# Routed-expert stage of the FFN: gate and up products computed with the intermediate dimension on partitions, and the PE transposes of the hidden tile removed

A Trainium2 kernel in raw Bass, reviewed for correctness before it was run.

## The reference

~~~python
import numpy as np
import jax
import jax.numpy as jnp
def _softmax(x, axis=-1):
    return jax.nn.softmax(x, axis=axis)
def _gelu(x):
    return jax.nn.gelu(x, approximate=True)
def _silu(x):
    return jax.nn.silu(x)
def _sigmoid(x):
    return jax.nn.sigmoid(x)
def _layernorm(x, axis=-1, eps=1e-05):
    m = jnp.mean(x, axis=axis, keepdims=True)
    v = jnp.var(x, axis=axis, keepdims=True)
    return (x - m) / jnp.sqrt(v + eps)
def _scatter_add(tgt, idx, src, axis=0):
    return tgt.at[idx].add(src)
def _segment_sum(src, seg, n):
    return jax.ops.segment_sum(src, seg, n)
kernel_name = 'mk_xattn_ffn_d1_seqx_r4_7ac368'
def setup_inputs(seed: int=0):
    np.random.seed(seed)
    _w = jnp.asarray
    def _rec_inputs():
        import jax
        import jax.numpy as jnp
        _rk = jax.random.key(seed)
        x = -0.0002928 + 1 * jax.random.normal(jax.random.fold_in(_rk, 1), (16, 256, 256), jnp.float32)
        _lenS = 256 - jax.random.randint(jax.random.fold_in(_rk, 7), (16,), 0, max(1, 256 // 4) + 1, jnp.int32)
        _lenS2 = 256 - jax.random.randint(jax.random.fold_in(_rk, 8), (16,), 0, max(1, 256 // 4) + 1, jnp.int32)
        _ctx_1024P = jax.random.normal(jax.random.fold_in(_rk, 11), (16, 16, 256), jnp.float32)
        _ctx_1024c = jax.random.dirichlet(jax.random.fold_in(_rk, 511), 0.3 * jnp.ones((16,), jnp.float32), (16, 256))
        _ctx_1024t = jnp.einsum('bsk,bkd->bsd', _ctx_1024c, _ctx_1024P)
        _ctx_1024t = _ctx_1024t * jax.lax.rsqrt(jnp.mean(jnp.square(_ctx_1024t)) + 1e-12) * 0.953939
        ctx_1024 = -1.39393e-06 + 0.999914 * (_ctx_1024t + 0.3 * jax.random.normal(jax.random.fold_in(_rk, 611), (16, 256, 256), jnp.float32))
        _validS = jnp.arange(256)[None, :] < _lenS[:, None]
        _validS2 = jnp.arange(256)[None, :] < _lenS2[:, None]
        _causal = jnp.tril(jnp.ones((256, 256), dtype=bool))
        mask_1x1xSxS2_ik0 = jnp.where(jnp.broadcast_to(_validS2[0:1, None, None, :], (1, 1, 256, 256)), 0, 1).astype(jnp.int32)
        return (x, ctx_1024, mask_1x1xSxS2_ik0)
    x, ctx_1024, mask_1x1xSxS2_ik0 = _rec_inputs()
    def _L0_xattn_setup():
        import jax, jax.numpy as jnp
        import numpy as np
        B, T, D, H = (2, 512, 256, 16)
        DK = D // H
        key = jax.random.key(seed)
        ks = jax.random.split(key, 12)
        s = 1.0 / np.sqrt(D)
        inp = {'Q': jax.random.normal(ks[0], (B, T, D), jnp.float32), 'K': jax.random.normal(ks[1], (B, T, D), jnp.float32), 'V': jax.random.normal(ks[2], (B, T, D), jnp.float32), 'mask': jnp.tril(jnp.ones((T, T), jnp.int32))[None, None], 'Wq_w': jax.random.normal(ks[3], (D, D), jnp.float32) * s, 'Wq_b': jax.random.normal(ks[4], (D,), jnp.float32) * s, 'Wk_w': jax.random.normal(ks[5], (D, D), jnp.float32) * s, 'Wk_b': jax.random.normal(ks[6], (D,), jnp.float32) * s, 'Wv_w': jax.random.normal(ks[7], (D, D), jnp.float32) * s, 'Wv_b': jax.random.normal(ks[8], (D,), jnp.float32) * s, 'Wo_w': jax.random.normal(ks[9], (D, D), jnp.float32) * s, 'Wo_b': jax.random.normal(ks[10], (D,), jnp.float32) * s}
        return inp
    _L0_xattn_all = _L0_xattn_setup()
    _L0_xattn_in = {k: v for k, v in _L0_xattn_all.items() if k in ('Wq_w', 'Wq_b', 'Wk_w', 'Wk_b', 'Wv_w', 'Wv_b', 'Wo_w', 'Wo_b')}
    del _L0_xattn_all
    def _L0_ffn_setup():
        import jax, jax.numpy as jnp
        import numpy as np
        HIDDEN_SIZE = 256
        NUM_EXPERTS = 8
        MOE_INTERMEDIATE_SIZE = 352
        NUM_EXPERTS_PER_TOK = 2
        SHARED_EXPERT_INTERMEDIATE_SIZE = 704
        B, T = (2, 256)
        W_SCALE = 0.02
        key = jax.random.key(seed)
        ks = jax.random.split(key, 8)
        H, E, I, SI = (HIDDEN_SIZE, NUM_EXPERTS, MOE_INTERMEDIATE_SIZE, SHARED_EXPERT_INTERMEDIATE_SIZE)
        return {'x': jax.random.normal(ks[0], (B, T, H), jnp.float32), 'gate_w': jax.random.normal(ks[1], (E, H), jnp.float32) * W_SCALE, 'experts_gate_up': jax.random.normal(ks[2], (E, 2 * I, H), jnp.float32) * W_SCALE, 'experts_down': jax.random.normal(ks[3], (E, H, I), jnp.float32) * W_SCALE, 'shared_gate_w': jax.random.normal(ks[4], (SI, H), jnp.float32) * W_SCALE, 'shared_up_w': jax.random.normal(ks[5], (SI, H), jnp.float32) * W_SCALE, 'shared_down_w': jax.random.normal(ks[6], (H, SI), jnp.float32) * W_SCALE, 'shared_expert_gate_w': jax.random.normal(ks[7], (1, H), jnp.float32) * W_SCALE}
    _L0_ffn_all = _L0_ffn_setup()
    _L0_ffn_in = {k: v for k, v in _L0_ffn_all.items() if k in ('gate_w', 'experts_gate_up', 'experts_down', 'shared_gate_w', 'shared_up_w', 'shared_down_w', 'shared_expert_gate_w')}
    del _L0_ffn_all
    return {'x': x, 'ctx_1024': ctx_1024, 'mask_1x1xSxS2_ik0': mask_1x1xSxS2_ik0, 'L0_xattn_Wq_w': _L0_xattn_in['Wq_w'], 'L0_xattn_Wq_b': _L0_xattn_in['Wq_b'], 'L0_xattn_Wk_w': _L0_xattn_in['Wk_w'], 'L0_xattn_Wk_b': _L0_xattn_in['Wk_b'], 'L0_xattn_Wv_w': _L0_xattn_in['Wv_w'], 'L0_xattn_Wv_b': _L0_xattn_in['Wv_b'], 'L0_xattn_Wo_w': _L0_xattn_in['Wo_w'], 'L0_xattn_Wo_b': _L0_xattn_in['Wo_b'], 'L0_ffn_gate_w': _L0_ffn_in['gate_w'], 'L0_ffn_experts_gate_up': _L0_ffn_in['experts_gate_up'], 'L0_ffn_experts_down': _L0_ffn_in['experts_down'], 'L0_ffn_shared_gate_w': _L0_ffn_in['shared_gate_w'], 'L0_ffn_shared_up_w': _L0_ffn_in['shared_up_w'], 'L0_ffn_shared_down_w': _L0_ffn_in['shared_down_w'], 'L0_ffn_shared_expert_gate_w': _L0_ffn_in['shared_expert_gate_w']}
def reference(x, ctx_1024, mask_1x1xSxS2_ik0, L0_xattn_Wq_w, L0_xattn_Wq_b, L0_xattn_Wk_w, L0_xattn_Wk_b, L0_xattn_Wv_w, L0_xattn_Wv_b, L0_xattn_Wo_w, L0_xattn_Wo_b, L0_ffn_gate_w, L0_ffn_experts_gate_up, L0_ffn_experts_down, L0_ffn_shared_gate_w, L0_ffn_shared_up_w, L0_ffn_shared_down_w, L0_ffn_shared_expert_gate_w):
    import jax
    import jax.numpy as jnp
    def _L0_xattn_ref(Q, K, V, mask, Wq_w, Wq_b, Wk_w, Wk_b, Wv_w, Wv_b, Wo_w, Wo_b):
        import jax, jax.numpy as jnp
        import numpy as np
        B, T, D, H = (2, 512, 256, 16)
        DK = D // H
        b, tq, c = Q.shape
        tk = K.shape[1]
        q = (Q @ Wq_w + Wq_b).reshape(b, tq, H, DK).transpose(0, 2, 1, 3)
        k = (K @ Wk_w + Wk_b).reshape(b, tk, H, DK).transpose(0, 2, 1, 3)
        v = (V @ Wv_w + Wv_b).reshape(b, tk, H, DK).transpose(0, 2, 1, 3)
        scores = jnp.einsum('bhqd,bhkd->bhqk', q, k) / jnp.sqrt(jnp.float32(DK))
        scores = jnp.where(mask == 0, jnp.float32(-1000000000.0), scores)
        attn = jax.nn.softmax(scores, axis=-1)
        out = jnp.einsum('bhqk,bhkd->bhqd', attn, v)
        out = out.transpose(0, 2, 1, 3).reshape(b, tq, c)
        return out @ Wo_w + Wo_b
    def _L0_ffn_ref(x, gate_w, experts_gate_up, experts_down, shared_gate_w, shared_up_w, shared_down_w, shared_expert_gate_w):
        import jax, jax.numpy as jnp
        import numpy as np
        HIDDEN_SIZE = 256
        NUM_EXPERTS = 8
        MOE_INTERMEDIATE_SIZE = 352
        NUM_EXPERTS_PER_TOK = 2
        SHARED_EXPERT_INTERMEDIATE_SIZE = 704
        B, T = (2, 256)
        W_SCALE = 0.02
        Bx, Tx, H = x.shape
        E = gate_w.shape[0]
        I = experts_down.shape[2]
        x_flat = x.reshape(Bx * Tx, H)
        logits = x_flat @ gate_w.T
        scores = jax.nn.softmax(logits, axis=-1)
        _, topk_ids = jax.lax.top_k(scores, NUM_EXPERTS_PER_TOK)
        in_topk = jax.nn.one_hot(topk_ids, E, dtype=x.dtype).sum(axis=1)
        w = scores * in_topk
        gu = jnp.einsum('nh,eih->nei', x_flat, experts_gate_up)
        g, u = (gu[..., :I], gu[..., I:])
        h = jax.nn.silu(g) * u
        expert_out = jnp.einsum('nei,ehi->neh', h, experts_down)
        out = jnp.einsum('neh,ne->nh', expert_out, w)
        shared = jax.nn.silu(x_flat @ shared_gate_w.T) * (x_flat @ shared_up_w.T) @ shared_down_w.T
        shared_weight = jax.nn.sigmoid(x_flat @ shared_expert_gate_w.T)
        out = out + shared_weight * shared
        return out.reshape(Bx, Tx, H)
    x = x + _L0_xattn_ref(_layernorm(x, axis=-1), ctx_1024, ctx_1024, mask_1x1xSxS2_ik0, L0_xattn_Wq_w, L0_xattn_Wq_b, L0_xattn_Wk_w, L0_xattn_Wk_b, L0_xattn_Wv_w, L0_xattn_Wv_b, L0_xattn_Wo_w, L0_xattn_Wo_b)
    x = x + _L0_ffn_ref(_layernorm(x, axis=-1), L0_ffn_gate_w, L0_ffn_experts_gate_up, L0_ffn_experts_down, L0_ffn_shared_gate_w, L0_ffn_shared_up_w, L0_ffn_shared_down_w, L0_ffn_shared_expert_gate_w)
    return x
_drawn_inputs = setup_inputs
def setup_inputs(seed=0):
    import zlib
    import numpy as np
    out = dict(_drawn_inputs(seed))
    spreads = {}
    factors = {'L0_xattn_Wq_b': 4.012,
     'L0_xattn_Wk_b': 8.0,
     'L0_ffn_gate_w': 8.0,
     'L0_ffn_experts_gate_up': 8.0,
     'L0_ffn_experts_down': 8.0,
     'L0_ffn_shared_gate_w': 4.693,
     'L0_ffn_shared_up_w': 4.608,
     'L0_ffn_shared_down_w': 4.634,
     'L0_ffn_shared_expert_gate_w': 8.0}
    for name, (base, spread) in spreads.items():
        noise = np.random.default_rng([zlib.crc32(name.encode()), seed]).standard_normal(out[name].shape)
        drawn = base * np.exp(spread * noise) if base else spread * noise
        out[name] = jnp.asarray(drawn.astype(out[name].dtype))
    for name, factor in factors.items():
        out[name] = (out[name] * factor).astype(out[name].dtype)
    return out
~~~

## The kernel before

This version passed the check below.

Parts that the change does not touch are left out, as marked.

~~~python
import concourse.bass as bass
from concourse import mybir
from contextlib import ExitStack
FP32 = mybir.dt.float32
FP16 = mybir.dt.float16
BF16 = mybir.dt.bfloat16
INT32 = mybir.dt.int32
UINT32 = mybir.dt.uint32
ALU = mybir.AluOpType
ACT = mybir.ActivationFunctionType
AX = mybir.AxisListType
P = 128
D = 256
NB = 16
SEQ = 256
TOK = NB * SEQ
NT = TOK // P
TT = SEQ // P
DC = D // P
H = 16
DK = D // H
NP = H // 2
HG = 4
NE = 8
INTER = 352
NX = NE + 2
IC = [128, 128, 96]
FW = 2 * DC * INTER + len(IC) * D
NC = len(IC)
SHARED = 2 * INTER
TAIL = SHARED - 5 * P
SUP = [(0, 2 * NC), (DC * 2 * NC * P + NC * D, 2 * NC - 1)]
SDOWN = [DC * 2 * NC * P, 2 * FW - NC * D]
UP0 = DC * INTER
DOWN0 = 2 * DC * INTER
ROWS = 48
EPS = 1e-5
MASKED = 2.0 ** 30
SCALE = DK ** -0.5
BLK = 512
NBLK = TOK // BLK
BT = BLK // P
TOPK = 2
NTILE = TOPK * TOK // P + NE - 1
REGION = TOK + P
XROWS = NE * REGION
NG = NE + 1
FILL = 6
BEFORE = 7
CHUNK = 256
STEPS = [(blk, e) for blk in range(NBLK) for e in range(2)]
SW = 2 * 2 * FW
TERMS = ((0, 0), (1, 0), (0, 1))
QUARTERS = ((0, 0), (1, 1), (0, 1), (1, 0))
# ... lines 55 to 60 left out
def block_kernel(nc, x, ctx, mask, w_in, bias_in, w_o, ffn_in, gate_in, ident_in, consts_in, tri_in, out, qk_scratch,
                 m_scratch, den_scratch, hT_dram, sw_dram, expert_rows, sorted_out):
    with ExitStack() as life:
        sb = lambda stack, n, s, t: stack.enter_context(nc.sbuf_tensor(n, s, t))
        sem = lambda n: life.enter_context(nc.semaphore(n))
# ... lines 66 to 106 left out
        moe.ps_st = [life.enter_context(nc.psum_tensor(f"ps_st{i}", [P, 4 * SEQ], FP32)) for i in range(2)]
        moe.ps_o = life.enter_context(nc.psum_tensor("ps_o", [P, HG * SEQ], FP32))
        moe.ps_m = [life.enter_context(nc.psum_tensor(f"ps_m{i}", [P, 2 * SEQ], FP32)) for i in range(2)]
# ... lines 110 to 141 left out
def attention(nc, sb, sem, xr, fwh, fwl, ident, moe, x, ctx, mask, w_in, bias_in, w_o, ffn_in, gate_in, ident_in,
# ... lines 143 to 145 left out
    with ExitStack() as here:
        t = lambda n, s, d: sb(here, n, s, d)
        WA = 3 * DC * D + HG * D
        STAGE = FW // 2
# ... lines 150 to 204 left out
        WQ, WK, WV, WO = 0, DC * D, 2 * DC * D, 3 * DC * D
# ... lines 206 to 242 left out
        ITER = NB + 5
        LATE, AWAY = 1, 2
        LAG_S, LAG_T, LAG_V = 8, 20, 21
# ... lines 246 to 256 left out
        RING = ("mt", "rt", "xt", "ct", "q", "k", "v", "ht", "o", "rk")
# ... lines 258 to 295 left out
        EXTRA, EXTRA_FROM = len(halves) - NB + 1, 5
# ... lines 297 to 330 left out
        FROM, SKIP = 8 * NB + LAG_S, (143, 149, 155)
        filler = dict(zip((g for g in range(FROM, 8 * ITER) if g not in SKIP), queue))
        LAST_T = 8 * NB - 1 + LAG_T
# ... lines 334 to 356 left out
        def _(eng):
# ... lines 358 to 364 left out
            eng.dma_start(mi[:, :, :], mask.rearrange("(t p) k -> p t k", p=P)).then_inc(s_mi, 16)
            eng.dma_start(ident[:, :], ident_in).then_inc(s_id, 16)
            eng.dma_start(aw32[:, 0:WV], w_in[:, 0:WV]).then_inc(s_aw, 16)
            load_c(0)
# ... lines 369 to 393 left out
            for i in range(ITER):
# ... lines 395 to 406 left out
                if i < NB:
                    if i + 1 < NB:
                        load_c(i + 1)
                    for what, hl, s_lo, s_w in ((0, qhl, s_ql, s_qw), (1, khl, s_kl, s_kw)):
                        eng.wait_ge(s_lo, i + 1)
                        eng.dma_start(qk_scratch[i, what, :, :, :, :].rearrange("h l r t -> r h l t"),
                                      hl[:, :, :, :]).then_inc(s_w, 16)
                    if i == 0:
                        eng.wait_ge(s_const, 8)
# ... lines 416 to 553 left out
        def _(eng):
            def shared_activation(i, u):
                piece = filled(i, u)
                if piece and piece[0] == "up":
# ... lines 558 to 566 left out
                    if k >= paired:
                        rows = slice(P - TAIL, P) if merged(n, c) else slice(0, P)
                        eng.activation(gs[k % 2][rows, :], ps_g[side(k)][0:TAIL if merged(n, c) else P, :],
                                       ACT.Silu).then_inc(moe.f_si, 1)
                    elif merged(n, c):
                        eng.wait_ge(moe.f_hl, k - 1)
                        eng.activation(gs[k % 2][P - TAIL:, :], ps_g[side(k)][0:TAIL, :], ACT.Tanh, scale=0.5)
                        eng.activation(hf[k % 2][P - TAIL:, :], ps_g[side(k)][0:TAIL, :], ACT.Copy).then_inc(moe.f_si, 1)
                    else:
                        eng.activation(gs[k % 2][:, :], ps_g[side(k)][:, :], ACT.Tanh, scale=0.5).then_inc(moe.f_si, 1)
            eng.wait_ge(s_aw, 16)
            eng.activation(awh[:, 0:WV], aw32[:, 0:WV], ACT.Copy).then_inc(s_awh, 1)
# ... lines 579 to 581 left out
            for i in range(ITER):
                for u in range(8):
# ... lines 584 to 636 left out
                    if (i, u) == (0, 2):
# ... lines 638 to 646 left out
                        eng.wait_ge(s_id, 16)
                        eng.activation(identb[:, :], ident[:, :], ACT.Copy).then_inc(s_idb, 1)
                        eng.activation(identh[:, :], ident[:, :], ACT.Copy).then_inc(s_idb, 1)
                    _, st, pv = units(i, u)
                    if st:
# ... lines 652 to 660 left out
                    if piece:
# ... lines 662 to 667 left out
                        else:
                            eng.wait_ge(s_st, 8 * (NB - 1)) if n else eng.wait_ge(s_v, NB)
                        eng.activation(f_hi[n % 2][rows, c, :], hf[k % 2][rows, :], ACT.Copy).then_inc(moe.f_hh, 1)
                    if pv and pv[1] == 7:
                        b = pv[0]
# ... lines 673 to 706 left out
        def _(eng):
# ... lines 708 to 735 left out
            def shared_low(i, u):
                piece = taken(i, u, "up")
                if piece:
# ... lines 739 to 746 left out
                    low = f_hi[n % 2][0:TAIL, c, :] if merged(n, c) else f_lo[n % 2][:, c, :]
                    eng.tensor_tensor(low, hf[k % 2][rows, :], f_hi[n % 2][rows, c, :], ALU.subtract).then_inc(moe.f_hl, 1)
                piece = taken(i, u, "down")
                if piece:
# ... lines 751 to 803 left out
            for i in range(ITER):
                for u in range(8):
# ... lines 806 to 837 left out
                    for kind, b in uses(i, u):
# ... lines 839 to 878 left out
                        elif kind in ("q", "k"):
                            s_in, hl, s_out = (s_qh, qhl, s_ql) if kind == "q" else (s_kh, khl, s_kl)
                            eng.wait_ge(s_in, b + 1)
                            eng.tensor_tensor(hl[:, :, 1, :], bank((kind, b))[:, :].rearrange("p (h t) -> p h t", h=2),
                                              hl[:, :, 0, :], ALU.subtract).then_inc(s_out, 1)
                            eng.wait_ge(s_out, b + 1)
                            eng.nop().then_inc(free((kind, b)), 1)
# ... lines 886 to 919 left out
        def _(eng):
# ... lines 921 to 944 left out
            def scores_t(b, n):
# ... lines 946 to 951 left out
                for pp in range(2):
                    for hh, c in QUARTERS:
                        rows = slice(64 * hh, 64 * hh + ROWS + 1)
                        at, first = (2 * hh + pp) * SEQ, kt * P + 64 * c
                        last = mm(ps_t[64 * c:64 * c + 64, at:at + SEQ], ks[b % 3][rows, 2 * hg + pp, first:first + 64],
                                  qs[b % 3][rows, 2 * hg + pp, :], start=False, stop=pp == 1)
                last.then_inc(s_st, 1)
            def values(b, hg):
# ... lines 960 to 967 left out
                for kt in range(TT):
                    for j in range(4):
                        last = mm(ps_o[32 * j:32 * j + DK + 1, hg * SEQ:(hg + 1) * SEQ], vx[b % 3][:, kt, 4 * hg + j, :],
                                  expo[(8 * b + 2 * hg + kt) % 4][:, 2 * (j % 2) + j // 2, :], start=kt == 0, stop=kt == TT - 1)
                last.then_inc(s_pv, 1)
            def transposes(kind, b, src):
                wait_bank(eng, (kind, b))
                o = bank((kind, b))
                for dc in range(DC):
                    for tt in range(TT):
                        at = dc * SEQ + tt * P
                        last = eng.transpose(o[:, at:at + P], src[:, tt, dc * P:(dc + 1) * P], ident[:, :])
                return last
            def project(kind, b, w0, srcT, ones, bias):
                wait_bank(eng, (kind, b))
                o = bank((kind, b))
                for hh in range(2):
                    oo = o[:, hh * SEQ:(hh + 1) * SEQ]
                    mm(oo, bhl[:, bias * D + hh * P:bias * D + (hh + 1) * P], ones, start=True, stop=False)
                    for dc in range(DC):
                        at = w0 + dc * D + hh * P
                        for wl, xl in TERMS:
                            w = (awh, awl)[wl]
                            last = mm(oo, w[:, at:at + P], srcT[xl][:, dc * SEQ:(dc + 1) * SEQ], start=False,
                                      stop=dc == DC - 1 and xl == 1)
                return last
            def shared_piece(i, u):
                piece = filled(i, u)
                if piece and piece[0] == "up":
# ... lines 997 to 1003 left out
                    prior = earlier(k)
                    for half, o, s_out in ((0, ps_g[side(k)], moe.f_gd), (1, ps_u[side(k)], moe.f_ud)):
                        if merged(n, c) and half:
                            continue
# ... lines 1008 to 1034 left out
            for i in range(ITER):
                for u in range(8):
# ... lines 1037 to 1042 left out
                    for kind, b in uses(i, u):
                        if kind == "o":
                            wait_bank(eng, (kind, b))
                            eng.wait_ge(s_onl, b + 1)
                            for tt in range(TT):
                                o = bank((kind, b))[:, tt * D:(tt + 1) * D]
                                mm(o, ones, bhl[:, 3 * D:4 * D], start=True, stop=False)
                                for hg in range(HG):
                                    for wl, xl in TERMS:
                                        w = (woh, wol)[wl]
                                        last = mm(o, (onh, onl)[xl][:, hg, tt * P:(tt + 1) * P],
                                                  w[:, hg * D:(hg + 1) * D], start=False,
                                                  stop=hg == HG - 1 and xl == 1)
                            last.then_inc(s_o, 1)
                        elif kind == "ht":
# ... lines 1058 to 1078 left out
                        elif kind == "mt":
                            wait_bank(eng, (kind, b))
                            eng.wait_ge(s_mx, 8 * b + 8)
                            for tt in range(TT):
                                last = eng.transpose(bank((kind, b))[0:H, tt * P:(tt + 1) * P], mx[b % 2][:, tt, :], ident[:, :])
                            last.then_inc(s_mt, 1)
                        elif kind == "xt":
# ... lines 1086 to 1103 left out
                        elif kind == "v":
# ... lines 1105 to 1107 left out
                            for tt in range(TT):
                                o = bank((kind, b))[:, tt * D:(tt + 1) * D]
                                mm(o, ones, bhl[:, 2 * D:3 * D], start=True, stop=False)
                                for dc in range(DC):
                                    for wl, xl in TERMS:
                                        w = (awh, awl)[wl]
                                        at = dc * SEQ + tt * P
                                        last = mm(o, cT[xl][:, at:at + P], w[:, WV + dc * D:WV + (dc + 1) * D],
                                                  start=False, stop=dc == DC - 1 and xl == 1)
                            last.then_inc(s_v, 1)
                    if (i, u) == (0, 2):
                        wait_bank(eng, "mask")
                        eng.wait_ge(s_mbf, 1)
                        for kt in range(TT):
                            for qt in range(TT):
                                at = kt * SEQ + qt * P
                                last = eng.transpose(bank("mask")[:, at:at + P], nz[:, qt, kt * P:(kt + 1) * P], ident[:, :])
                        last.then_inc(s_mbT, 1)
                        wait_bank(eng, "any")
                        for qt in range(TT):
                            last = mm(bank("any")[:, qt * P:(qt + 1) * P], anyq[:, qt:qt + 1].broadcast_to([P, P]), ident[:, :],
                                      start=True, stop=True)
                        last.then_inc(s_anyb, 1)
# ... lines 1131 to 1137 left out
def route(eng, link, moe, b, s_sel):
    rows = slice(TT * b, TT * b + TT)
    eng.wait_ge(moe.s_ex, 2 * b + 2)
    link(eng.tensor_reduce(moe.tot[:, :], moe.ex[:, :, :], axis=AX.X, op=ALU.add))
# ... lines 1142 to 1173 left out
def slots_of(eng, link, moe, b):
    rows = slice(TT * b, TT * b + TT)
    link(eng.tensor_tensor(moe.pick[:, :, :, :], moe.chosen[:, :, :, :],
                           moe.place[:, :, :].unsqueeze(1).broadcast_to([P, TOPK, TT, NE]), ALU.mult))
    link(eng.tensor_reduce(moe.slotf[:, :, :], moe.pick[:, :, :, :], axis=AX.X, op=ALU.add))
    eng.tensor_copy(moe.slot[:, :, rows], moe.slotf[:, :, :]).then_inc(moe.s_slot, 1)
def scatter(eng, moe, b, hrow, expert_rows):
    eng.wait_ge(moe.s_slot, b + 1)
    for tt in range(TT):
        for j in range(TOPK):
            n = TT * b + tt
            eng.indirect_dma_start(expert_rows, bass.IndirectOffsetOnAxis(moe.slot[:, j, n:n + 1], 0),
                                   hrow[:, tt, :], None).then_inc(moe.s_sc[b % 3], 16)
def exponentials(eng, moe, b):
# ... lines 1188 to 1196 left out
def router(eng, moe, ps, hT):
    for tt in range(TT):
        for dc in range(DC):
            for wl, xl in TERMS:
                last = eng.matmul(ps[:, 16 * tt:16 * tt + NG], hT[:, xl, dc, tt * P:(tt + 1) * P],
                                  (moe.gh, moe.gl)[wl][:, dc, :], start=dc == 0 and (wl, xl) == (0, 0),
                                  stop=dc == DC - 1 and xl == 1)
    return last
def shared_weights(eng, moe, sw_dram, i):
    cols = slice(i * CHUNK, (i + 1) * CHUNK)
    part = sum(cols.start >= end for end in (SDOWN[0], SUP[1][0], SDOWN[1]))
    eng.dma_start(moe.sw[:, :, cols], sw_dram[:, :, cols].rearrange("l p w -> p l w")).then_inc(moe.f_w[part], 16)
# ... lines 1209 to 1221 left out
def shared_up(eng, moe, n, c, half, o):
    blk, e = STEPS[n]
    first, blocks = SUP[e]
    col = (blocks // 2 + c) if half else blocks - 1 if merged(n, c) else c
    for dc in range(DC):
        at = first + (dc * blocks + col) * P
        for wl, xl in TERMS:
            last = eng.matmul(o[:, :], moe.sw[:, wl, at:at + P], moe.hT[blk % 2][:, :, xl, dc, :],
                              start=dc == 0 and (wl, xl) == (0, 0), stop=dc == DC - 1 and xl == 1)
    return last
def shared_down(eng, moe, n, j, o, hh, hl):
    e = STEPS[n][1]
    for c in range(NC):
        at = SDOWN[e] + c * D
        for wl, xl in ((0, 0), (1, 0)) if merged(n, c) else TERMS:
            last = eng.matmul(o, (hh, hl)[xl][:, c, j * P:(j + 1) * P], moe.sw[:, wl, at:at + D],
                              start=c == 0 and (wl, xl) == (0, 0),
                              stop=c == NC - 1 and (wl, xl) == ((1, 0) if merged(n, c) else (0, 1)))
    return last
def ffn(nc, sb, sem, xr, fwh, fwl, ident, moe, consts_in, hT_dram, sw_dram, expert_rows, sorted_out, out):
    identh, best, wshared, slot = moe.identh, moe.best, moe.wshared, moe.slot
    if True:
        NGB = 5
# ... lines 1245 to 1263 left out
        packed = packed.bitcast(UINT32)
        flat_expo = [e[:, :, :].rearrange("p a t -> p (a t)") for e in moe.expo]
        halfs = [e.bitcast(FP16) for e in flat_expo]
        xg = [halfs[0][:, 2 * D * i:2 * D * (i + 1)] for i in range(3)]
        xgT = [h.rearrange("p (l c t) -> p l c t", l=2, c=DC) for h in (halfs[0][:, 6 * D:8 * D], halfs[1][:, 0:2 * D])]
        ys = [flat_expo[1][:, D * (i + 1):D * (i + 2)] for i in range(3)]
        ya = [y.rearrange("p (j d) -> p j d", j=TOPK)
              for y in (flat_expo[2][:, 0:2 * D], flat_expo[2][:, 2 * D:4 * D], flat_expo[3][:, 0:2 * D],
                        flat_expo[3][:, 2 * D:4 * D], moe.vx[0][:, 0:2 * D])]
        gs, hf, hh, hl = moe.gs, moe.hf, moe.hh, moe.hl
        ps_g, ps_u, ps_d = moe.ps_g, moe.ps_u, moe.ps_d
        half_of = lambda ps: ps[:, :].bitcast(FP16)
        f_c, f_after = moe.f_c, moe.f_after
        f_pad = sem("f_pad"); f_emap = sem("f_emap")
        f_rows = sem("f_rows")
        f_gd, f_ud, f_si, f_hf, f_hh = moe.f_gd, moe.f_ud, moe.f_si, moe.f_hf, moe.f_hh
        f_hl, f_dn, f_acc = moe.f_hl, moe.f_dn, moe.f_acc
        f_out = sem("f_out")
        f_dch = sem("f_dch")
        r_x = [sem(f"r_x{i}") for i in range(3)]
        r_t = sem("r_t"); r_tx = sem("r_tx"); r_g = sem("r_g"); r_u = sem("r_u"); r_si = sem("r_si"); r_hf = sem("r_hf")
        r_ht = sem("r_ht"); r_hh = sem("r_hh"); r_hl = sem("r_hl"); r_y = sem("r_y"); r_ys = sem("r_ys")
        r_pad = sem("r_pad")
        r_st = [sem(f"r_st{i}") for i in range(3)]
        r_ga = [sem(f"r_ga{i}") for i in range(NGB)]
        r_add = sem("r_add")
        block = moe.block
        @block.sync
        def _(eng):
            def load(k):
                if k == 0:
                    eng.wait_ge(f_after, 2)
                    for e in range(NE):
                        end = eng.value_load(after[0:1, e:e + 1], min_val=e * REGION, max_val=e * REGION + TOK)
                        eng.dma_start(expert_rows[bass.ds(end, P), :], zero_row[:, :]).then_inc(f_pad, 16)
                    for i in range(3):
                        eng.wait_ge(moe.s_sc[i], 64 * len(range(i, NB, 3)))
                    eng.wait_ge(f_pad, 16 * NE)
                    eng.wait_ge(f_rows, 1)
                at = eng.value_load(rowmap[0:1, k:k + 1], min_val=0, max_val=XROWS - P)
                if k >= 3:
                    eng.wait_ge(r_t, k - 2)
                eng.dma_start(xg[k % 3][:, :], expert_rows[bass.ds(at, P), :]).then_inc(r_x[k % 3], 16)
            for k in range(NTILE):
                load(k)
# ... lines 1309 to 1318 left out
        def _(eng):
            for k in range(NTILE):
                eng.wait_ge(r_ys, k + 1)
                eng.dma_start(sorted_out[k * P:(k + 1) * P, :], ys[k % 3][:, :]).then_inc(r_st[k % 3], 16)
            for i in range(3):
                eng.wait_ge(r_st[i], 16 * len(range(i, NTILE, 3)))
            eng.wait_ge(f_rows, 2)
            for n in range(NT):
                if n >= NGB:
                    eng.wait_ge(r_add, n - NGB + 1)
                for j in range(2):
                    eng.indirect_dma_start(ya[n % NGB][:, j, :], None, sorted_out,
                                           bass.IndirectOffsetOnAxis(packed[:, j, n:n + 1], 0)).then_inc(r_ga[n % NGB], 16)
        @block.scalar
        def _(eng):
            def shared(n):
                for c in range(NC):
                    k = NC * n + c
                    rows = slice(P - TAIL, P) if merged(n, c) else slice(0, P)
                    eng.wait_ge(f_gd, k + 1)
                    if k >= 2:
                        eng.wait_ge(f_hf, k - 1)
                    eng.activation(gs[k % 2][rows, :], ps_g[k % 2][0:TAIL if merged(n, c) else P, :], ACT.Silu).then_inc(f_si, 1)
                    eng.wait_ge(f_hf, k + 1)
                    if n >= 2:
                        eng.wait_ge(f_dn, 2 * (n - 1))
                    eng.activation(hh[n % 2][rows, c, :], hf[k % 2][rows, :], ACT.Copy).then_inc(f_hh, 1)
            for n in range(FILL, BEFORE):
                shared(n)
            for k in range(NTILE + 2):
                if k < NTILE:
                    eng.wait_ge(r_g, k + 1)
                    if k >= 2:
                        eng.wait_ge(r_hf, k - 1)
                    else:
                        eng.wait_ge(f_hf, NC * BEFORE)
                    eng.activation(gs[k % 2][:, 0:INTER], ps_g[k % 2][:, 0:INTER], ACT.Silu).then_inc(r_si, 1)
                if 0 <= k - 1 < NTILE:
                    eng.wait_ge(r_ht, k)
                    if k - 1 >= 2:
                        eng.wait_ge(r_y, k - 2)
                    else:
                        eng.wait_ge(f_dn, 2 * BEFORE)
                    eng.activation(hh[(k - 1) % 2][:, :, 0:P],
                                   ps_d[1 + (k - 1) % 2][:, 0:3 * P].rearrange("p (c t) -> p c t", c=3),
                                   ACT.Copy).then_inc(r_hh, 1)
                if 0 <= k - 2 < NTILE:
                    eng.wait_ge(r_y, k - 1)
                    if k - 2 >= 3:
                        eng.wait_ge(r_st[(k - 2) % 3], 16 * ((k - 2) // 3))
                    eng.activation(ys[(k - 2) % 3][:, :], ps_d[3][:, 0:D], ACT.Copy).then_inc(r_ys, 1)
            for n in range(BEFORE, len(STEPS)):
                shared(n)
        @block.vector
        def _(eng):
            chain = [0]
            def link(ins):
                chain[0] += 1
                ins.then_inc(f_dch, 1)
                eng.wait_ge(f_dch, chain[0])
            def tables():
                c3 = cmp_[:, :].rearrange("p (e n) -> p e n", e=NE)
                link(eng.tensor_tensor(held[:, :], moe.base, regions, ALU.subtract))
                link(eng.tensor_tensor(c3, held[:, :].unsqueeze(2).broadcast_to([P, NE, NT]),
                                       tile_starts.unsqueeze(1).broadcast_to([P, NE, NT]), ALU.is_gt))
                link(eng.tensor_reduce(ntl[:, :], c3, axis=AX.X, op=ALU.add))
# ... lines 1385 to 1419 left out
            def combine(n):
                blk, e = STEPS[n]
                for j in range(BT):
# ... lines 1423 to 1428 left out
                    tile = xr[:, BT * blk + j, :]
                    src = ps_d[2 * (n % 2) + j // 2][:, (j % 2) * D:(j % 2 + 1) * D]
                    last = eng.scalar_tensor_tensor(tile, src, wshared[:, BT * blk + j:BT * blk + j + 1], tile, ALU.mult, ALU.add)
                    if j % 2:
                        last.then_inc(f_acc, 1)
                combined[0] = n + 1
            def shared(n, also=iter(())):
                for c in range(NC):
                    k = NC * n + c
                    rows = slice(P - TAIL, P) if merged(n, c) else slice(0, P)
                    eng.wait_ge(f_si, k + 1)
                    if not merged(n, c):
                        eng.wait_ge(f_ud, ups(n, c))
                    if k >= 2:
                        eng.wait_ge(f_hl, k - 1)
                    up = ps_g if merged(n, c) else ps_u
                    eng.tensor_tensor(hf[k % 2][rows, :], up[k % 2][rows, :], gs[k % 2][rows, :], ALU.mult).then_inc(f_hf, 1)
                    eng.wait_ge(f_hh, k + 1)
                    low = hh[n % 2][0:TAIL, c, :] if merged(n, c) else hl[n % 2][:, c, :]
                    eng.tensor_tensor(low, hf[k % 2][rows, :], hh[n % 2][rows, c, :], ALU.subtract).then_inc(f_hl, 1)
                    next(also, None)
            def gathered(n):
                eng.wait_ge(r_ga[n % NGB], 32 * (n // NGB + 1))
                tile = xr[:, n, :]
                if combined[0] > 2 * (n // BT):
                    eng.wait_ge(f_acc, 2 * min(combined[0], 2 * (n // BT) + 2))
                link(eng.scalar_tensor_tensor(tile, ya[n % NGB][:, 0, :], best[:, n, 0:1], tile, ALU.mult, ALU.add))
                eng.scalar_tensor_tensor(tile, ya[n % NGB][:, 1, :], best[:, n, 1:2], tile, ALU.mult, ALU.add)\
                    .then_inc(r_add, 1)
                added[0] = n + 1
            sorting = tables()
            eng.wait_ge(moe.s_st, 8 * NB)
            next(sorting)
            shared_gate(eng, link, moe, range(2 * TT * FILL - 2 * TT, NT))
            for n in range(FILL, BEFORE):
                shared(n, sorting)
                combine(n - 1)
            combine(BEFORE - 1)
            for i in range(2):
                eng.memset(hf[i][:, INTER:3 * P], 0.0).then_inc(r_pad, 1)
            eng.wait_ge(r_pad, 2)
            def transposed(k):
                eng.wait_ge(r_t, k + 1)
                if k >= 2:
                    eng.wait_ge(r_u, k - 1)
                eng.tensor_copy(xgT[k % 2][:, :, :, :],
                                half_of(ps_d[0])[:, 0:4 * P].rearrange("p (l c t) -> p l c t", l=2, c=DC)).then_inc(r_tx, 1)
            transposed(0)
            for k in range(NTILE + 1):
                if k < NTILE:
                    eng.wait_ge(r_si, k + 1)
                    eng.wait_ge(r_u, k + 1)
                    if k >= 2:
                        eng.wait_ge(r_ht, k - 1)
                    eng.tensor_tensor(hf[k % 2][:, 0:INTER], ps_u[k % 2][:, 0:INTER], gs[k % 2][:, 0:INTER],
                                      ALU.mult).then_inc(r_hf, 1)
                if k + 1 < NTILE:
                    transposed(k + 1)
                if k % 4 == 3:
                    next(sorting, None)
                if k:
                    b = k - 1
                    eng.wait_ge(r_hh, b + 1)
                    eng.tensor_tensor(hl[b % 2][:, :, 0:P], ps_d[1 + b % 2][:, 0:3 * P].rearrange("p (c t) -> p c t", c=3),
                                      hh[b % 2][:, :, 0:P], ALU.subtract).then_inc(r_hl, 1)
            for n in range(BEFORE, len(STEPS)):
                shared(n)
                if n > BEFORE:
                    combine(n - 1)
                    while added[0] < (4 * (n - BEFORE)):
                        gathered(added[0])
            combine(len(STEPS) - 1)
        @block.tensor
        def _(eng):
            mm = eng.matmul
            def up(n):
                blk, e = STEPS[n]
                if e == 0:
                    eng.wait_ge(moe.f_ht[blk % 2], 16 * (blk // 2 + 1))
                for c in range(NC):
                    k = NC * n + c
                    for half, o, s_out in ((0, ps_g[k % 2], f_gd), (1, ps_u[k % 2], f_ud)):
                        if merged(n, c) and half:
                            continue
                        if n == BEFORE and c < 2:
                            eng.wait_ge(r_hf, NTILE)
                        elif n == FILL and c < 2:
                            eng.wait_ge(f_hf, k - 1)
                        else:
                            eng.wait_ge(f_si if half == 0 and not merged(n - (c < 2), (c + 1) % NC) else f_hf, k - 1)
                        shared_up(eng, moe, n, c, half, o).then_inc(s_out, 1)
            def down(n):
                eng.wait_ge(f_hl, NC * n + NC)
                if n == FILL - 1:
                    eng.wait_ge(moe.s_free[0], moe.ring_uses[0])
                    eng.wait_ge(moe.s_free[1], moe.ring_uses[1])
                eng.wait_ge(f_acc, 2 * (n - 1))
                if n == BEFORE:
                    eng.wait_ge(r_ys, NTILE)
                    eng.wait_ge(r_hl, NTILE)
                for j in range(BT):
                    last = shared_down(eng, moe, n, j, ps_d[2 * (n % 2) + j // 2][:, (j % 2) * D:(j % 2 + 1) * D],
                                       hh[n % 2], hl[n % 2])
                    if j % 2:
                        last.then_inc(f_dn, 1)
            for n in range(FILL, BEFORE):
                up(n)
                down(n - 1)
            down(BEFORE - 1)
            expert = [None]
            def rows_T(k):
                eng.wait_ge(r_x[k % 3], 16 * (k // 3 + 1))
                if k:
                    eng.wait_ge(r_tx, k)
                else:
                    eng.wait_ge(f_acc, 2 * BEFORE)
                for part in range(2):
                    for dc in range(DC):
                        at = part * DC + dc
                        last = eng.transpose(half_of(ps_d[0])[:, at * P:(at + 1) * P],
                                             xg[k % 3][:, at * P:(at + 1) * P], identh[:, :])
                last.then_inc(r_t, 1)
            eng.wait_ge(f_emap, 1)
            experts = {}
            rows_T(0)
            for k in range(NTILE + 2):
                if k < NTILE:
                    experts[k] = e = eng.value_load(emap[0:1, k:k + 1], min_val=0, max_val=NE - 1)
                    eng.wait_ge(r_tx, k + 1)
                    for w0, o, s_out in ((0, ps_g[k % 2], r_g), (UP0, ps_u[k % 2], r_u)):
                        if k >= 2:
                            eng.wait_ge(r_si if w0 == 0 else r_hf, k - 1)
                        else:
                            eng.wait_ge(f_hf, NC * BEFORE)
                        for dc in range(DC):
                            for wl, xl in TERMS:
                                last = mm(o[:, 0:INTER], xgT[k % 2][:, xl, dc, :],
                                          (fwh, fwl)[wl][:, bass.ds(e, 1), w0 + dc * INTER:w0 + (dc + 1) * INTER],
                                          start=dc == 0 and (wl, xl) == (0, 0), stop=dc == DC - 1 and xl == 1)
                        last.then_inc(s_out, 1)
                if 0 <= k - 1 < NTILE:
                    b = k - 1
                    eng.wait_ge(r_hf, b + 1)
                    if b >= 2:
                        eng.wait_ge(r_hl, b - 1)
                    for c in range(3):
                        last = eng.transpose(ps_d[1 + b % 2][:, c * P:(c + 1) * P], hf[b % 2][:, c * P:(c + 1) * P],
                                             ident[:, :])
                    last.then_inc(r_ht, 1)
                if k + 1 < NTILE:
                    rows_T(k + 1)
                if 0 <= k - 2 < NTILE:
                    b = k - 2
                    eng.wait_ge(r_hl, b + 1)
                    if b:
                        eng.wait_ge(r_ys, b)
                    e = experts.pop(b)
                    for c in range(3):
                        at = DOWN0 + c * D
                        for wl, xl in TERMS:
                            last = mm(ps_d[3][:, 0:D], (hh, hl)[xl][b % 2][:, c, 0:P],
                                      (fwh, fwl)[wl][:, bass.ds(e, 1), at:at + D],
                                      start=c == 0 and (wl, xl) == (0, 0), stop=c == 2 and xl == 1)
                    last.then_inc(r_y, 1)
            for n in range(BEFORE, len(STEPS)):
                up(n)
                if n > BEFORE:
                    down(n - 1)
            down(len(STEPS) - 1)
def kernel(x, ctx_1024, mask_1x1xSxS2_ik0, L0_xattn_Wq_w, L0_xattn_Wq_b, L0_xattn_Wk_w, L0_xattn_Wk_b,
           L0_xattn_Wv_w, L0_xattn_Wv_b, L0_xattn_Wo_w, L0_xattn_Wo_b, L0_ffn_gate_w, L0_ffn_experts_gate_up,
           L0_ffn_experts_down, L0_ffn_shared_gate_w, L0_ffn_shared_up_w, L0_ffn_shared_down_w,
           L0_ffn_shared_expert_gate_w):
    import numpy as np
    import concourse.bacc as bacc
    from concourse.bass_utils import run_bass_kernel_spmd
    a = np.asarray
    halves = np.concatenate([np.arange(hh * DK + d, D, 2 * DK) for hh in range(2) for d in range(DK)])
    def rows(w):
        return a(w).reshape(DC, P, -1).transpose(1, 0, 2).reshape(P, -1)
    w_in = np.concatenate([rows(a(L0_xattn_Wq_w)[:, halves]), rows(a(L0_xattn_Wk_w)[:, halves]), rows(L0_xattn_Wv_w)], 1)
    bias = np.concatenate([a(L0_xattn_Wq_b)[halves], a(L0_xattn_Wk_b)[halves], a(L0_xattn_Wv_b), a(L0_xattn_Wo_b)])[None]
    w_o = np.zeros((HG, 4, 32, D), np.float32)
    w_o[:, :, 0:DK] = a(L0_xattn_Wo_w).reshape(HG, 4, DK, D)
    w_o = w_o.reshape(HG, P, D).transpose(1, 0, 2).reshape(P, HG * D)
    ffn_w = np.zeros((NX, P, FW), np.float32)
    for e in range(NE):
        ffn_w[e, :, 0:UP0] = rows(a(L0_ffn_experts_gate_up)[e, :INTER].T)
        ffn_w[e, :, UP0:DOWN0] = rows(a(L0_ffn_experts_gate_up)[e, INTER:].T)
        padded = np.zeros((len(IC) * P, D), np.float32)
        padded[0:INTER] = a(L0_ffn_experts_down)[e].T
        ffn_w[e, :, DOWN0:] = padded.reshape(len(IC), P, D).transpose(1, 0, 2).reshape(P, -1)
    gate, up, down = a(L0_ffn_shared_gate_w).T, a(L0_ffn_shared_up_w).T, a(L0_ffn_shared_down_w).T
    cut, end = NC * P, SHARED - TAIL
# ... lines 1623 to 1641 left out
    d = {k: nc.dram_tensor(k, v.shape, mybir.dt.from_np(v.dtype), kind="ExternalInput").ap() for k, v in arrays.items()}
    out = nc.dram_tensor("out_dram", (TOK, D), FP32, kind="ExternalOutput").ap()
    qk_scratch = nc.dram_tensor("qk_scratch", (NB, 2, 2, 2, P, SEQ), FP16, kind="Internal").ap()
    m_scratch = nc.dram_tensor("m_scratch", (NB, H, SEQ), FP16, kind="Internal").ap()
    sw_dram = nc.dram_tensor("sw_dram", (2, P, 2 * FW), FP16, kind="Internal").ap()
    hT_dram = nc.dram_tensor("hT_dram", (NB, P, 2 * DC * SEQ), FP16, kind="Internal").ap()
    den_scratch = nc.dram_tensor("den_scratch", (NB, 2, H * SEQ), FP32, kind="Internal").ap()
    expert_rows = nc.dram_tensor("expert_rows", (XROWS, 2 * D), FP16, kind="Internal").ap()
    sorted_out = nc.dram_tensor("sorted_out", (NTILE * P, D), FP32, kind="Internal").ap()
# ... lines 1651 to 1656 left out
~~~

## The change

The routed-expert loop now uses the expert weights as the stationary operand and the transposed token rows as the moving one. Gate and up therefore come out as [intermediate, token], which is already the layout that the down projection needs. The three fp32 PE transposes per tile, their two PSUM banks, the `r_ht` handshake and the zero padding of `hf` are dropped. ScalarE and VectorE split `hf` into its fp16 high and low halves straight from SBUF, and the down projection contracts only the real 128, 128 and 96 rows.

~~~diff
--- before.py
+++ after.py
@@ -1281,10 +1281,9 @@
         f_out = sem("f_out")
         f_dch = sem("f_dch")
         r_x = [sem(f"r_x{i}") for i in range(3)]
         r_t = sem("r_t"); r_tx = sem("r_tx"); r_g = sem("r_g"); r_u = sem("r_u"); r_si = sem("r_si"); r_hf = sem("r_hf")
-        r_ht = sem("r_ht"); r_hh = sem("r_hh"); r_hl = sem("r_hl"); r_y = sem("r_y"); r_ys = sem("r_ys")
-        r_pad = sem("r_pad")
+        r_hh = sem("r_hh"); r_hl = sem("r_hl"); r_y = sem("r_y"); r_ys = sem("r_ys")
         r_st = [sem(f"r_st{i}") for i in range(3)]
         r_ga = [sem(f"r_ga{i}") for i in range(NGB)]
         r_add = sem("r_add")
         block = moe.block
@@ -1351,17 +1350,16 @@
                     if k >= 2:
                         eng.wait_ge(r_hf, k - 1)
                     else:
                         eng.wait_ge(f_hf, NC * BEFORE)
-                    eng.activation(gs[k % 2][:, 0:INTER], ps_g[k % 2][:, 0:INTER], ACT.Silu).then_inc(r_si, 1)
+                    eng.activation(gs[k % 2][:, 0:NC * P], ps_g[k % 2][:, 0:NC * P], ACT.Silu).then_inc(r_si, 1)
                 if 0 <= k - 1 < NTILE:
-                    eng.wait_ge(r_ht, k)
+                    eng.wait_ge(r_hf, k)
                     if k - 1 >= 2:
                         eng.wait_ge(r_y, k - 2)
                     else:
                         eng.wait_ge(f_dn, 2 * BEFORE)
-                    eng.activation(hh[(k - 1) % 2][:, :, 0:P],
-                                   ps_d[1 + (k - 1) % 2][:, 0:3 * P].rearrange("p (c t) -> p c t", c=3),
+                    eng.activation(hh[(k - 1) % 2][:, :, 0:P], hf[(k - 1) % 2][:, 0:NC * P].rearrange("p (c t) -> p c t", c=NC),
                                    ACT.Copy).then_inc(r_hh, 1)
                 if 0 <= k - 2 < NTILE:
                     eng.wait_ge(r_y, k - 1)
                     if k - 2 >= 3:
@@ -1463,11 +1461,8 @@
             for n in range(FILL, BEFORE):
                 shared(n, sorting)
                 combine(n - 1)
             combine(BEFORE - 1)
-            for i in range(2):
-                eng.memset(hf[i][:, INTER:3 * P], 0.0).then_inc(r_pad, 1)
-            eng.wait_ge(r_pad, 2)
             def transposed(k):
                 eng.wait_ge(r_t, k + 1)
                 if k >= 2:
                     eng.wait_ge(r_u, k - 1)
@@ -1478,19 +1473,19 @@
                 if k < NTILE:
                     eng.wait_ge(r_si, k + 1)
                     eng.wait_ge(r_u, k + 1)
                     if k >= 2:
-                        eng.wait_ge(r_ht, k - 1)
-                    eng.tensor_tensor(hf[k % 2][:, 0:INTER], ps_u[k % 2][:, 0:INTER], gs[k % 2][:, 0:INTER],
+                        eng.wait_ge(r_hl, k - 1)
+                    eng.tensor_tensor(hf[k % 2][:, 0:NC * P], ps_u[k % 2][:, 0:NC * P], gs[k % 2][:, 0:NC * P],
                                       ALU.mult).then_inc(r_hf, 1)
                 if k + 1 < NTILE:
                     transposed(k + 1)
                 if k % 4 == 3:
                     next(sorting, None)
                 if k:
                     b = k - 1
                     eng.wait_ge(r_hh, b + 1)
-                    eng.tensor_tensor(hl[b % 2][:, :, 0:P], ps_d[1 + b % 2][:, 0:3 * P].rearrange("p (c t) -> p c t", c=3),
+                    eng.tensor_tensor(hl[b % 2][:, :, 0:P], hf[b % 2][:, 0:NC * P].rearrange("p (c t) -> p c t", c=NC),
                                       hh[b % 2][:, :, 0:P], ALU.subtract).then_inc(r_hl, 1)
             for n in range(BEFORE, len(STEPS)):
                 shared(n)
                 if n > BEFORE:
@@ -1524,9 +1519,8 @@
                     eng.wait_ge(moe.s_free[1], moe.ring_uses[1])
                 eng.wait_ge(f_acc, 2 * (n - 1))
                 if n == BEFORE:
                     eng.wait_ge(r_ys, NTILE)
-                    eng.wait_ge(r_hl, NTILE)
                 for j in range(BT):
                     last = shared_down(eng, moe, n, j, ps_d[2 * (n % 2) + j // 2][:, (j % 2) * D:(j % 2 + 1) * D],
                                        hh[n % 2], hl[n % 2])
                     if j % 2:
@@ -1559,37 +1553,30 @@
                         if k >= 2:
                             eng.wait_ge(r_si if w0 == 0 else r_hf, k - 1)
                         else:
                             eng.wait_ge(f_hf, NC * BEFORE)
-                        for dc in range(DC):
-                            for wl, xl in TERMS:
-                                last = mm(o[:, 0:INTER], xgT[k % 2][:, xl, dc, :],
-                                          (fwh, fwl)[wl][:, bass.ds(e, 1), w0 + dc * INTER:w0 + (dc + 1) * INTER],
-                                          start=dc == 0 and (wl, xl) == (0, 0), stop=dc == DC - 1 and xl == 1)
+                        for c in range(NC):
+                            for dc in range(DC):
+                                at = w0 + dc * INTER + c * P
+                                for wl, xl in TERMS:
+                                    last = mm(o[:, c * P:(c + 1) * P], (fwh, fwl)[wl][:, bass.ds(e, 1), at:at + P],
+                                              xgT[k % 2][:, xl, dc, :], start=dc == 0 and (wl, xl) == (0, 0),
+                                              stop=dc == DC - 1 and xl == 1)
                         last.then_inc(s_out, 1)
-                if 0 <= k - 1 < NTILE:
-                    b = k - 1
-                    eng.wait_ge(r_hf, b + 1)
-                    if b >= 2:
-                        eng.wait_ge(r_hl, b - 1)
-                    for c in range(3):
-                        last = eng.transpose(ps_d[1 + b % 2][:, c * P:(c + 1) * P], hf[b % 2][:, c * P:(c + 1) * P],
-                                             ident[:, :])
-                    last.then_inc(r_ht, 1)
                 if k + 1 < NTILE:
                     rows_T(k + 1)
                 if 0 <= k - 2 < NTILE:
                     b = k - 2
                     eng.wait_ge(r_hl, b + 1)
                     if b:
                         eng.wait_ge(r_ys, b)
                     e = experts.pop(b)
-                    for c in range(3):
-                        at = DOWN0 + c * D
+                    for c in range(NC):
+                        at, real = DOWN0 + c * D, slice(0, IC[c])
                         for wl, xl in TERMS:
-                            last = mm(ps_d[3][:, 0:D], (hh, hl)[xl][b % 2][:, c, 0:P],
-                                      (fwh, fwl)[wl][:, bass.ds(e, 1), at:at + D],
-                                      start=c == 0 and (wl, xl) == (0, 0), stop=c == 2 and xl == 1)
+                            last = mm(ps_d[3][:, 0:D], (hh, hl)[xl][b % 2][real, c, 0:P],
+                                      (fwh, fwl)[wl][real, bass.ds(e, 1), at:at + D],
+                                      start=c == 0 and (wl, xl) == (0, 0), stop=c == NC - 1 and xl == 1)
                     last.then_inc(r_y, 1)
             for n in range(BEFORE, len(STEPS)):
                 up(n)
                 if n > BEFORE:
~~~

## The check

The check is the build for the chip, then a run in the instruction-level simulator with its race detector on. The run must end, and the outputs must be finite and agree with the reference within bounds. The ways it can end:

A. it passes
B. a data race: two accesses to the same memory (SBUF, PSUM or DRAM) that nothing orders, a PSUM bank conflict among them
C. a semaphore race: a wait that different increments can meet, or an increment or clear that is not ordered with a wait and can change what the wait sees
D. deadlock or hang: instructions wait on each other for ever, whether the build finds the cycle, the simulator stops, or the run times out
E. NaN or inf turns up in an output or on the way
F. wrong values: finite, but they differ from the reference by more than the check allows
G. a read of memory that was never written or still holds another tile's data, or an access out of bounds
H. the build refuses the kernel: no space, an operand or instruction that the hardware rules do not allow, or a check of the builder such as low-precision accumulation
I. the chip stops the program with an error

## The review, before the run

**Layout.** Each product has `lhsT = fw[:, ds(e,1), at:at+P]` (K = 128 model rows, M = 128) and `rhs = xgT[k % 2][:, xl, dc, :]` (K = 128, N = 128 tokens). The output is [intermediate, token] in `o[:, c*P:(c+1)*P]`. Three chunks use 384 of a bank's 512 fp32 columns. The down product takes `hh[real, c, 0:P]` as [intermediate, token], so its output is still [token, D].

**Overhang of chunk 2.** `at:at+P` covers 128 columns where only 96 belong to the chunk.
- Gate reads 256..384 and 608..736. Up reads 960..1088 and 1312..1440. `FW` is 2176, so all stay in bounds.
- The old code read every one of these columns over 128 rows, so they are written and finite.
- The 32 extra rows therefore hold ordinary-sized wrong products in `gs`, `hf`, `hh` and `hl`. `real = slice(0, IC[c])` stops at partition 96, so they never enter a sum.

**PSUM flags.** Each chunk opens with `start` and finishes both `dc` and all `TERMS` before the next chunk starts in that bank. A later `start` clears only the written-bits of finished groups. The PSUM page of the Trainium skill confirms that such a start clears bits and leaves data.

**`hf`.**
- VectorE writes it under `r_hf`. ScalarE reads it after `wait_ge(r_hf, k)` for tile k-1.
- VectorE reads it for `hl` after `r_hh >= b+1`, which itself follows `r_hf >= b+1`, so the same-engine read-after-write is covered.
- Reuse at tile k waits `r_hl >= k-1`, the increment of tile k-2. That operation had waited for ScalarE's read of the same tile.
- At k = 0 and 1, the shared phase's readers are closed by `combine(BEFORE - 1)`. It consumes the down products that PE issued after `f_hl >= NC*n + NC`.
- The removed memset is not missed, since the multiply now writes all 384 columns.

**`hh` and `hl`.** ScalarE overwrites `hh[b%2]` after `r_y >= b-1`, so the down product of tile b-2 has finished. Its wait on `r_hf >= b+1` also implies `r_hl >= b-1`, so VectorE's read of the old `hh` is over. VectorE's `hl` write inherits both through `r_hh`.

**`gs`, `ps_g`, `ps_u`.** The waits are unchanged and the wider slices stay in the same buffers and banks. After the loop, ScalarE has seen `r_hf >= 71` (`NTILE` is 71), so the shared phase may reuse `gs`.

**Return to shared steps.** `down(BEFORE)` writes `ps_d[2]` and `ps_d[3]`.
- Without the transposes, nothing in the expert loop touches `ps_d[1]` or `ps_d[2]`. Dropping `wait_ge(r_hl, NTILE)` therefore loses no ordering.
- `ps_d[3]` is covered by `r_ys`, and `ps_d[0]` by `r_tx`.
- The shared rewrite of `hf[0]` waits on `f_si`. ScalarE issues that after `r_y >= 71`, which implies `r_hl >= 71`.

**Deadlock.**
- At trip k, VectorE needs `r_hl` from its own trip k-1. ScalarE needs `r_hf` from VectorE trip k-1 and `r_y >= k-2` from PE trip k-1.
- PE's down for k-2 needs `r_hl` from VectorE trip k-1. PE issues gate, up and `rows_T(k+1)` before it.
- Every wait points to an earlier trip or to an earlier stage of the same trip. No cycle was found, including the tail trips 71 and 72.

**Names.** Every displayed use of `r_ht` and `r_pad` is gone. The omitted lines of `ffn` concern tables, output, combine and the loads from `hT_dram` for the later shared steps.

**Numerics.** The same three fp16 terms accumulate in fp32. The high/low split of fp32 `hf` is the same as before, without the pass through PE.

**Least trusted place.** The stationary operand is now `[P, 1, 128]` at a register-held expert offset. Earlier only the moving operand was dynamic, so a builder rule specific to weights would show here. A K of 96 starting at partition 0 is less doubtful, since other matmuls already use partial K.

Chances: A 88%, B 3%, C 1%, D 1%, E 1%, F 2%, G 1%, H 3%, I 0%.

Forecast: A

## The result

The version passed the check. It also gave the right result on a Trainium2 chip.

## An earlier try

An earlier version of this change failed with a data race:

~~~text
RaceCondition: Single-core race (core 0)
WRITE(qk1) without proper synchronization with prior op READ(qk1) which is DVE instruction #846, but this WRITE is only synchronized with DVE instructions through #845.
Prior Instruction I-13405 : DVE TensorTensor wait:S[r_hh]>=1 out=[dt.float16@hl0_set:[[1536, 128], [512, 3], [1, 128]]] in=[dt.float32@qk1_set+1024:[[2048, 128], [1, 384]], dt.float16@awl_set:[[1536, 128], [512, 3], [1, 128]]] op=AluOpType.subtract  update:S[r_hl]++1
Current Instruction I-13408 : DVE TensorTensor wait:S[r_u]>=3 out=[dt.float32@qk1_set+1024:[[2048, 128], [1, 384]]] in=[dt.float32@ps_st0_set+512:[[1024, 128], [1, 384]], dt.float32@maskq_set:[[512, 128], [1, 384]]] op=AluOpType.mult  update:S[r_hf]++1
~~~

From that version to this one:

~~~diff
--- before.py
+++ after.py
@@ -1467,18 +1467,20 @@
                 if k >= 2:
                     eng.wait_ge(r_u, k - 1)
                 eng.tensor_copy(xgT[k % 2][:, :, :, :],
                                 half_of(ps_d[0])[:, 0:4 * P].rearrange("p (l c t) -> p l c t", l=2, c=DC)).then_inc(r_tx, 1)
             transposed(0)
             for k in range(NTILE + 1):
                 if k < NTILE:
                     eng.wait_ge(r_si, k + 1)
                     eng.wait_ge(r_u, k + 1)
+                    if k >= 2:
+                        eng.wait_ge(r_hl, k - 1)
                     eng.tensor_tensor(hf[k % 2][:, 0:NC * P], ps_u[k % 2][:, 0:NC * P], gs[k % 2][:, 0:NC * P],
                                       ALU.mult).then_inc(r_hf, 1)
                 if k + 1 < NTILE:
                     transposed(k + 1)
                 if k % 4 == 3:
                     next(sorting, None)
                 if k:
                     b = k - 1
                     eng.wait_ge(r_hh, b + 1)
~~~

## Which parts matter

Each of these was run through the same check:

- the change without its part at lines 1285 to 1286 (from `r_ht = sem("r_ht"); r_hh = sem("r_hh"); r_hl = sem("r_hl"); r_y = sem(`) of the kernel before: passed the check

## Why

**`hf` under its new readers.** Before the change, PE's transposes read `hf`, and `r_ht` guarded its reuse. Now ScalarE reads it for `hh` and VectorE reads it for `hl`.
- The multiply of tile k overwrites the buffer of tile k-2. It is held by `eng.wait_ge(r_hl, k - 1)`, which is exactly tile k-2's increment.
- That one wait covers both readers. The subtract carrying the increment had itself waited `eng.wait_ge(r_hh, b + 1)`, and `r_hh` is raised by ScalarE's copy out of `hf`.

The earlier try decides this place. It lacked the wait and failed with a race.
- The reader in the message waits `S[r_hh]>=1`, so it is the subtract of b = 0 in trip 1. The writer waits `S[r_u]>=3`, so it is the multiply of k = 2. Both touch `hf[0]`.
- In trip 1 VectorE issues the multiply, then the copy of `transposed(2)`, then this subtract. The step `next(sorting, None)` does not run at k = 1.
- PE's products for k = 2 wait `eng.wait_ge(r_tx, k + 1)`. So `r_u` at 3 proves the copy of `transposed(2)`, and nothing after it. That fits "only synchronized with DVE instructions through #845" against a reader numbered 846.
- Issue order on one engine did not satisfy the detector. Adding the two lines is the whole difference to the version that passed.

**First use of `hf` after the shared steps.** Tiles 0 and 1 have no `r_hl` wait. Before them, `down(BEFORE - 1)` on PE waits for `f_hl` at 21. PE then runs `rows_T(0)`, which raises `r_t`, and VectorE waits for that in `transposed(0)`. All shared readers of `hf` are done by then.

**`hh` and `hl`.** ScalarE refills `hh` for tile b after `r_y` has reached b-1. PE's down product for tile b-2 had waited `eng.wait_ge(r_hl, b + 1)` with its own b. PE's reads and VectorE's read of the old `hh` are therefore both over. The write of `hl` inherits this through `r_hh`.

**Three groups in one bank.** The loop over `c` is outermost, so each chunk's six matmuls end before the next chunk's `start`. Moving `c` inside `dc` would let a later `start` clear the written-bits of an open group, and its partial sum would be overwritten (not run). The PSUM page of the Trainium skill describes this loss.

**The 32 overhanging rows of chunk 2.** `at:at + P` reads 32 columns of a neighbouring weight block. They lie inside `FW` = 2176 and were read before the change too, so the extra rows hold finite wrong products. `real = slice(0, IC[c])` keeps them out of the down sum. A second guard is visible on the host: `padded` is zero in rows 352 to 383, so without the slice those rows would meet zero weights. Dropping `real` was not run.

**Leaving the loop.** `down(BEFORE)` writes `ps_d[2]` and `ps_d[3]`. The expert loop no longer uses `ps_d[2]`, and `r_ys` at 71 covers `ps_d[3]`. The removed wait for `r_hl` at 71 guarded VectorE's reads of a bank that it no longer reads.

**What stays open.** The run that kept the old semaphore declarations passed, so their removal is only tidying. The dropped memset, the dropped `r_hl` wait in `down` and the `real` slice were never run apart. Whether the earlier try's race would have given wrong numbers on a chip was not run.

## On a chip

Issue order on one engine does not make a read-after-write safe in silicon: the VectorE page of the Trainium skill reports stale reads between consecutive Vector instructions with no semaphore. That measurement is of reads after writes, while the earlier try's pair was a write after a read. In the shown expert loop the `hf` write-then-read and read-then-rewrite pairs are ordered through `r_hf`, `r_hh` and `r_hl`, and this version did give the right result on a Trainium2 chip.

## The review in hindsight

The forecast was right. The deciding step was "Reuse at tile k waits `r_hl >= k-1`, the increment of tile k-2. That operation had waited for ScalarE's read of the same tile." The earlier try confirms that this was the load-bearing line, since without it the detector reported that very pair. The review checked the count, k-1 against tile k-2, and that one semaphore covers two reading engines.

The place named as least trusted, a stationary operand at a register-held expert offset, was accepted by the build and ran on the chip.

One step is thinner than it needed to be. For tiles 0 and 1 the review leaned on `combine(BEFORE - 1)`, whose waits are in lines left out. A route in printed lines exists: `down(BEFORE - 1)` waits for `f_hl`, `rows_T(0)` follows on PE, and `transposed(0)` waits for `r_t`. The overhang argument also missed the second guard, the zero rows of `padded`. Neither changes the outcome.

## What to carry to other kernels

When a change takes a buffer's reader off one engine and gives the buffer readers on others, the old reuse wait goes with the old reader, so list the new readers and find, for each of them, the wait before the rewrite that follows its read. In this check program order did not stand in for that wait when reader and writer share an engine: the earlier try failed on two Vector instructions in program order. Check that the waited count is the increment of the tile whose buffer is overwritten, and that this increment in turn follows the other engine's read.
